# A change to a kernel

A Trainium2 kernel in raw Bass. Each change is traced through the code before it is run; then its result is given, and at the end why.

## The inputs

From the reference program:

~~~python
kernel_name = 'mk_seq_postln_d1_jaxref_r4_920df3'
_drawn_inputs = setup_inputs
def setup_inputs(seed: int=0):
    np.random.seed(seed)
    _w = jnp.asarray
    def _L0_attn_setup():
        import jax, jax.numpy as jnp
        import numpy as np
        B, T, C, H = (2, 512, 256, 16)
        HS = C // H
        def _rope_cos_sin(t, hs):
            pos = jnp.arange(t, dtype=jnp.float32)[:, None]
            i = jnp.arange(1, hs // 2 + 1, dtype=jnp.float32)[None]
            theta = 1.0 / 10000.0 ** (2.0 * (i - 1.0) / hs)
            ang = pos * theta
            return (jnp.cos(ang), jnp.sin(ang))
        def _apply_rope(u, cos, sin):
            u2 = u.reshape(*u.shape[:-1], HS // 2, 2)
            x0, x1 = (u2[..., 0], u2[..., 1])
            c = cos[None, None]
            s = sin[None, None]
            r0 = x0 * c - x1 * s
            r1 = x0 * s + x1 * c
            return jnp.stack([r0, r1], axis=-1).reshape(u.shape)
        key = jax.random.key(seed)
        ks = jax.random.split(key, 5)
        return {'x': jax.random.normal(ks[0], (B, T, C), dtype=jnp.float32), 'W_qkv': jax.random.normal(ks[1], (C, 3 * C), dtype=jnp.float32) * 0.02, 'b_qkv': jax.random.normal(ks[2], (3 * C,), dtype=jnp.float32) * 0.02, 'W_proj': jax.random.normal(ks[3], (C, C), dtype=jnp.float32) * 0.02, 'b_proj': jax.random.normal(ks[4], (C,), dtype=jnp.float32) * 0.02}
    _L0_attn_in = _L0_attn_setup()
    def _L0_ffn_setup():
        import jax, jax.numpy as jnp
        import numpy as np
        B, S, D = (4, 512, 256)
        E = 8
        DFF = 1024
        CAP_FACTOR = 1.25
        key = jax.random.key(seed)
        ks = jax.random.split(key, 4)
        std_gate = float(np.sqrt(0.1 / D))
        inputs = jax.random.normal(ks[0], (B, S, D), dtype=jnp.float32)
        gate_w = jax.random.normal(ks[1], (E, D), dtype=jnp.float32) * std_gate
        w1 = jax.random.normal(ks[2], (E, D, DFF), dtype=jnp.float32) * (1.0 / np.sqrt(D))
        b1 = jnp.zeros((E, DFF), dtype=jnp.float32)
        w2 = jax.random.normal(ks[3], (E, DFF, D), dtype=jnp.float32) * (1.0 / np.sqrt(DFF))
        b2 = jnp.zeros((E, D), dtype=jnp.float32)
        return {'inputs': inputs, 'gate_w': gate_w, 'w1': w1, 'b1': b1, 'w2': w2, 'b2': b2}
    _L0_ffn_in = _L0_ffn_setup()
    _d = {'L0_attn_x': _L0_attn_in['x'], 'L0_attn_W_qkv': _L0_attn_in['W_qkv'], 'L0_attn_b_qkv': _L0_attn_in['b_qkv'], 'L0_attn_W_proj': _L0_attn_in['W_proj'], 'L0_attn_b_proj': _L0_attn_in['b_proj'], 'L0_ffn_gate_w': _L0_ffn_in['gate_w'], 'L0_ffn_w1': _L0_ffn_in['w1'], 'L0_ffn_b1': _L0_ffn_in['b1'], 'L0_ffn_w2': _L0_ffn_in['w2'], 'L0_ffn_b2': _L0_ffn_in['b2']}
    _x0 = _d['L0_attn_x']
    _d['L0_attn_x'] = jax.random.normal(jax.random.fold_in(jax.random.key(seed), 1), (2, 2048, 256), dtype=_x0.dtype)
    del _x0
    return _d
def setup_inputs(seed=0):
    import zlib
    import numpy as np
    out = dict(_drawn_inputs(seed))
    spreads = {'L0_ffn_b1': (0.0, 0.569), 'L0_ffn_b2': (0.0, 0.406)}
    factors = {'L0_attn_W_qkv': 6.14, 'L0_attn_b_qkv': 4.281, 'L0_attn_W_proj': 3.342}
    for name, (base, spread) in spreads.items():
        noise = np.random.default_rng([zlib.crc32(name.encode()), seed]).standard_normal(out[name].shape)
        drawn = base * np.exp(spread * noise) if base else spread * noise
        out[name] = jnp.asarray(drawn.astype(out[name].dtype))
    for name, factor in factors.items():
        out[name] = (out[name] * factor).astype(out[name].dtype)
    return out
~~~

## The kernel

This version passes the check below. Parts that the changes do not touch are left out, as marked.

~~~python
import math
from contextlib import ExitStack
import numpy as np
import concourse.bass as bass
from concourse import mybir
F32 = mybir.dt.float32
BF16 = mybir.dt.bfloat16
I32 = mybir.dt.int32
U32 = mybir.dt.uint32
ALU = mybir.AluOpType
ACT = mybir.ActivationFunctionType
AX = mybir.AxisListType
P = 128
B, T, C, H = 2, 2048, 256, 16
HS = C // H
KT = C // P
E, DFF = 8, 1024
CAP = math.ceil(1.25 * B * T / E)
CHUNK = 512
NCH = T // CHUNK
TPC = CHUNK // P
# ... lines 22 to 32 left out
VW = 2 * HS
LOWEST = -3.0e38
def in_register(engine, value):
    return value if isinstance(value, int) else engine.to_reg(value)
def project_qkv(nc, x, wqk, wv, bqk, bv2, rope_cos, rope_sin, ident, no_rows, pieces_d, v_d, slots_d):
    with ExitStack() as ctx:
        def sb(name, shape, dt=F32):
            return ctx.enter_context(nc.sbuf_tensor(name, shape, dt))
        def ps(name, shape, dt=F32):
            return ctx.enter_context(nc.psum_tensor(name, shape, dt))
        def sem(name):
            return ctx.enter_context(nc.semaphore(name))
        wqk_s = sb("wqk_s", [P, KT, 2 * C])
        wv_s = sb("wv_s", [P, KT, C])
# ... lines 47 to 50 left out
        id_s = sb("p1_id", [P, P])
        xin = [sb(f"xin{i}", [P, TPC, C]) for i in range(2)]
        xT = [sb(f"xT{i}", [P, KT, CHUNK]) for i in range(2)]
# ... lines 54 to 61 left out
        psT = ps("psT", [P, KT, CHUNK])
        psP = ps("psP", [P, QKG, CHUNK])
        psV = ps("psV", [P, TPC, C])
# ... lines 65 to 90 left out
        def _(sp):
# ... lines 92 to 105 left out
            sp.dma_start(id_s[:], ident).then_inc(id_loaded, 16)
# ... lines 107 to 133 left out
        def _(pe):
            pe.wait_ge(id_loaded, 16)
            def turn(b, c):
                i, n = c % 2, NCH * b + c
                pe.wait_ge(x_loaded[i], 16 * (2 * b + c // 2 + 1))
                pe.wait_ge(xT_ready, 1 + KT * n)
                for kt in range(KT):
                    for t in range(TPC):
                        last = nc.tensor.transpose(psT[:, kt, t * P:(t + 1) * P],
                                                   xin[i][:, t, kt * P:(kt + 1) * P], id_s[:])
                last.then_inc(x_turned[i], 1)
            def project_qk(b, c):
                i, n = c % 2, NCH * b + c
                pe.wait_ge(xT_ready, 1 + KT * (n + 1))
                pe.wait_ge(raw_ready, 1 + QKG * n)
                for g in range(QKG):
                    for kt in range(KT):
                        last = nc.tensor.matmul(psP[:, g, :], wqk_s[:, kt, g * P:(g + 1) * P], xT[i][:, kt, :],
                                                start=(kt == 0), stop=(kt == KT - 1))
                    last.then_inc(qk_projected, 1)
            def project_v(b, c):
                i, n = c % 2, NCH * b + c
                pe.wait_ge(v_ready, 1 + 2 * n)
                for t in range(TPC):
                    for kt in range(KT):
                        last = nc.tensor.matmul(psV[:, t, :], xT[i][:, kt, t * P:(t + 1) * P], wv_s[:, kt, :],
                                                start=(kt == 0), stop=(kt == KT - 1))
                    if t % 2:
                        last.then_inc(v_projected, 1)
# ... lines 163 to 177 left out
        def _(act):
            def turn(b, c):
                i = c % 2
                act.wait_ge(x_turned[i], 1 + 2 * b + c // 2 + 1)
                for kt in range(KT):
                    nc.scalar.activation(xT[i][:, kt, :], psT[:, kt, :], ACT.Copy).then_inc(xT_ready, 1)
# ... lines 184 to 188 left out
            def cut_hi(b, c, g):
# ... lines 190 to 193 left out
                nc.scalar.activation(hi[i][:, g, :], raw[i][:, g, :], ACT.Copy).then_inc(hi_ready, 1)
            def cut_mid(b, c, g):
                i, n = c % 2, NCH * b + c
                act.wait_ge(rest_ready, QKG * n + g + 1)
                nc.scalar.activation(mid[i][:, g, :], rots[i][:, g, :], ACT.Copy).then_inc(mid_ready, 1)
# ... lines 199 to 218 left out
        def _(dve):
# ... lines 220 to 224 left out
            def rope(b, c, g):
# ... lines 226 to 234 left out
                nc.vector.tensor_tensor(rots[i][:, g, :], rot[i][:, g, :], sin_s[:, cols],
                                        ALU.mult).then_inc(rot_scaled, 1)
                dve.wait_ge(cos_scaled, done)
                dve.wait_ge(rot_scaled, done)
                nc.vector.tensor_tensor(raw[i][:, g, :], xcos[i][:, g, :], rots[i][:, g, :],
                                        ALU.add).then_inc(roped, 1)
# ... lines 241 to 246 left out
            with dve.Fori(0, B) as b:
                for c in range(NCH):
# ... lines 249 to 251 left out
                    for half in range(2):
                        dve.wait_ge(v_projected, 2 * (NCH * b + c) + half + 1)
                        tiles = slice(2 * half, 2 * half + 2)
                        nc.vector.tensor_tensor(vt[c % 2][:, tiles, :, 0:HS],
                                                psV[:, tiles, :].rearrange("p t (h d) -> p t h d", d=HS),
                                                bv_s[:].rearrange("p t (h d) -> p t h d", d=HS),
                                                ALU.add).then_inc(v_ready, 1)
# ... lines 259 to 261 left out
        def _(pool):
            def scale_cos(b, c, g):
# ... lines 264 to 267 left out
                nc.gpsimd.tensor_tensor(xcos[i][:, g, :], raw[i][:, g, :], cos_s[:, cols],
                                        ALU.mult).then_inc(cos_scaled, 1)
# ... lines 270 to 289 left out
MAXJOBS = [(i, t, j, min(CHUNK, (i + 1) * P - t * CHUNK), t == i // TPC)
# ... lines 291 to 295 left out
def max_plan():
    steps = range(FIRST_MAX, END_MAX)
    width = [CHUNK - STEPS[n][2] for n in steps]
    total, jobs = sum(width), [w for *_, w, _ in MAXJOBS]
    plan, m, seen = {}, 0, 0
    for n, w in zip(steps, width):
        seen += w
        start = m
        while m < NMAX and sum(jobs[:m + 1]) <= seen / total * sum(jobs) + 1e-6:
# ... lines 305 to 309 left out
def attention(nc, pieces_d, v_d, causal, ident16, o_d):
    with ExitStack() as ctx:
# ... lines 312 to 328 left out
        scores = [ctx.enter_context(nc.psum_tensor(f"scores{p}", [P, 2, CHUNK], F32)) for p in range(2)]
        ring = [ctx.enter_context(nc.psum_tensor(f"ring{i}", [P, CHUNK], F32)) for i in range(3)]
        out_p = ctx.enter_context(nc.psum_tensor("out_p", [P, CHUNK], F32))
# ... lines 332 to 351 left out
        def _(sp):
            for semaphore in primed:
                sp.sem_inc(semaphore, 1)
            def load_chunk(b, g, i, c):
                cols = slice(c * CHUNK, (c + 1) * CHUNK)
                for r, (qp, kp) in enumerate(TERMS):
                    rows = slice(r * HS, (r + 1) * HS)
                    for stack, side, piece in ((q_stack, 0, qp), (k_stack, 1, kp)):
                        sp.dma_start(stack[i][rows, :, cols],
# ... lines 361 to 405 left out
        def _(pe):
            def score_step(u, i, n, after=()):
                c, kb, off = STEPS[n]
                for p in range(2):
                    pe.wait_ge(exp_done[p], NSTEP * u + n)
                    for hh in range(2):
                        j = 2 * p + hh
                        last = nc.tensor.matmul(scores[p][:, hh, off:CHUNK],
# ... lines 414 to 416 left out
                    last.then_inc(scores_ready[p], 1)
                    if after:
                        after[p]()
            def pv_step(u, i, n):
# ... lines 421 to 427 left out
                for j in range(HPU):
                    last = nc.tensor.matmul(out_p[j * VW:(j + 1) * VW, off:CHUNK],
                                            v_s[i][:, kb, j * VW:(j + 1) * VW], probs[n % 2][:, j, off:CHUNK],
                                            start=(kb == 0), stop=(n == LAST[c]))
                last.then_inc(pv_done[n % 2], 1)
            def max_job(u, i, m):
                qt, t, j, w, _ = MAXJOBS[m]
                if not (isinstance(u, int) and u == 0 and m < 3):
# ... lines 436 to 483 left out
        def _(act):
# ... lines 485 to 492 left out
            def copy_o(u, c):
# ... lines 494 to 496 left out
                nc.scalar.activation(o_s[c % 2][:], out_p[:], ACT.Copy).then_inc(o_copied, 1)
# ... lines 498 to 511 left out
        def _(dve):
# ... lines 513 to 515 left out
            def read_max(u, m):
                qt, t, j, w, diag = MAXJOBS[m]
                out = part_max[:, qt, j, t:t + 1]
                if diag:
# ... lines 520 to 523 left out
                    if not (isinstance(u, int) and u == 0 and m < 4):
                        dve.wait_ge(ring_read, read)
                    nc.vector.tensor_tensor_reduce(out=scratch[:, j, 0:w], in0=ring[m % 3][:, 0:w],
                                                   in1=mask_s[:, CHUNK - w:CHUNK], scale=1.0, scalar=LOWEST,
                                                   op0=ALU.add, op1=ALU.max, accum_out=out).then_inc(ring_read, 1)
                else:
                    dve.wait_ge(ring_full, NRING * u + m + 1)
                    nc.vector.tensor_reduce(out, ring[m % 3][:, 0:w], axis=AX.X, op=ALU.max).then_inc(ring_read, 1)
            def fold_maxima(u):
                dve.wait_ge(ring_read, NRING * u + NMAX)
                nc.vector.tensor_reduce(row_max[:].rearrange("p j i -> p i j"), part_max[:], axis=AX.X,
                                        op=ALU.max).then_inc(fold, 1)
                dve.wait_ge(fold, N_FOLD * u + 1)
                nc.vector.tensor_scalar(max_pieces[:, :, 0, :], row_max[:], -1.0, None, ALU.mult).then_inc(fold, 1)
                dve.wait_ge(fold, N_FOLD * u + 2)
                nc.vector.scalar_tensor_tensor(max_rest[:], row_max[:], -1.0, max_pieces[:, :, 0, :],
                                               ALU.mult, ALU.subtract).then_inc(fold, 1)
# ... lines 541 to 559 left out
        def _(pool):
            for i in range(2):
                nc.gpsimd.memset(k_stack[i][SROWS:KROWS], 1.0).then_inc(ones_set, 1)
            with pool.Fori(0, UNITS) as u:
                for d, n in enumerate(DIAG):
# ... lines 565 to 570 left out
                    nc.gpsimd.affine_select(out=block_, in_=block_, compare_op=ALU.is_ge, fill=0.0, base=0,
                                            pattern=[[0, HPU], [1, P]], channel_multiplier=-1).then_inc(masked, 1)
RW = C + 4
PROB, TOKEN = C, C + 1
NOWHERE = 1.0e6
TILES = B * T // P
NBLK = CAP // P
FT = DFF // P
assert CAP == NBLK * P
def project_and_gate(nc, x, o_d, wproj, bproj, gate, ident, before, ones, prefer, slot_base, tok0, slots_d, out_d):
    with ExitStack() as ctx:
        def sb(name, shape, dt=F32):
            return ctx.enter_context(nc.sbuf_tensor(name, shape, dt))
        def ps(name, shape, dt=F32):
            return ctx.enter_context(nc.psum_tensor(name, shape, dt))
        def sem(name):
            return ctx.enter_context(nc.semaphore(name))
        wproj_s = sb("wproj_s", [P, KT, C])
        bproj_s = sb("bproj_s", [P, C])
        gate_s = sb("gate_s", [P, KT, E])
        id_s = sb("p3_id", [P, P])
        before_s = sb("before_s", [P, P], BF16)
        ones_s = sb("ones_s", [P, P], BF16)
        prefer_s = sb("prefer_s", [P, TPC, E])
        slot_base_s = sb("slot_base_s", [P, TPC, E])
        token_s = sb("token_s", [P, TPC])
        eps_s = sb("eps_s", [P, 1])
        primer = sb("p3_primer", [2, P])
        count_s = sb("count_s", [P, E])
        o_s = [sb(f"p3_o{i}", [P, NG, CHUNK]) for i in range(2)]
        x_s = [sb(f"p3_x{i}", [P, TPC, C]) for i in range(2)]
        xb = [sb(f"xb{i}", [P, TPC, C]) for i in range(2)]
        rden = [sb(f"rden{i}", [P, H]) for i in range(2)]
        y_s = [sb(f"y_s{i}", [P, H, HS]) for i in range(2)]
        yT = [sb(f"yT{i}", [P, KT, P]) for i in range(2)]
        res = [sb(f"res{i}", [P, TPC, C]) for i in range(2)]
        stats = [sb(f"stats{i}", [P, 6]) for i in range(2)]
        mv = [sb(f"mv{i}", [P, TPC, 2]) for i in range(2)]
        std = [sb(f"std{i}", [P, TPC]) for i in range(2)]
        rstd = [sb(f"rstd{i}", [P, TPC]) for i in range(2)]
        var1 = [sb(f"var1_{i}", [P, TPC]) for i in range(2)]
        var2 = [sb(f"var2_{i}", [P, TPC]) for i in range(2)]
        std2 = [sb(f"std2_{i}", [P, TPC]) for i in range(2)]
        rstd2 = [sb(f"rstd2_{i}", [P, TPC]) for i in range(2)]
        rows = [sb(f"rows{i}", [P, TPC, RW]) for i in range(2)]
        plain = [sb(f"plain{i}", [P, TPC, C]) for i in range(2)]
        x1T = sb("x1T", [P, KT, CHUNK])
        top = sb("top", [P, TPC])
        shifted = sb("shifted", [P, TPC, E])
        wanted = sb("wanted", [P, TPC, E])
        best = sb("best", [P, TPC])
        onehot = sb("onehot", [P, TPC, E], BF16)
        expd = sb("expd", [P, TPC, E])
        total = sb("total", [P, TPC])
        rank_all = sb("rank_all", [P, TPC, E])
        rank_own = sb("rank_own", [P, TPC, E])
        rank = sb("rank", [P, TPC])
        base_own = sb("base_own", [P, TPC, E])
        slot0 = sb("slot0", [P, TPC])
        dropped = sb("dropped", [P, TPC])
# ... lines 631 to 637 stand in the diff
        logits = psL[:, 0:TPC * E].rearrange("p (t e) -> p t e", e=E)
        ranks = psL[:, 64:64 + TPC * E].rearrange("p (t e) -> p t e", e=E)
        counts = psL[:, 128:128 + E]
        w_loaded = sem("w3_loaded")
        set_up = sem("set_up")
        loaded = [sem(f"loaded{i}") for i in range(2)]
        o_turned = sem("o_turned")
        y_ready = sem("y_ready")
        y_turned = sem("y_turned")
        yT_ready = sem("yT_ready")
        projected = sem("projected")
        xb_ready = sem("xb_ready")
        res_ready = sem("res_ready")
        den_ready = sem("den_ready")
        stat_ready = sem("stat_ready")
        mv_ready = sem("mv_ready")
        std_ready = sem("std_ready")
        rstd_ready = sem("rstd_ready")
        var_step = sem("var_step")
        std2_ready = sem("std2_ready")
        rstd2_ready = sem("rstd2_ready")
        rows_ready = sem("rows_ready")
        plain_ready = sem("plain_ready")
        plain_stored = [sem(f"plain_stored{i}") for i in range(2)]
        x1_turned = sem("x1_turned")
        x1T_ready = sem("x1T_ready")
        logits_ready = sem("logits_ready")
        gate_step = sem("gate_step")
        shifted_ready = sem("shifted_ready")
        exp_ready = sem("exp_ready")
        onehot_ready = sem("onehot_ready")
        ranks_ready = sem("ranks_ready")
        slots_ready = sem("slots_ready")
# ... lines 671 to 686 stand in the diff
            def load_two_ahead(n, i):
                turned, summed = in_register(sp, TPC * (n + 1)), in_register(sp, n + 1)
                sp.wait_ge(w_loaded, 16 * (n_w - 1))
                sp.wait_ge(o_turned, turned)
                sp.wait_ge(xb_ready, summed)
                load(n + 2, i)
            def store(n, i):
                done = in_register(sp, 1 + TPC * (n + 1))
                sp.wait_ge(w_loaded, 16 * (n_w - 1))
# ... lines 696 to 701 stand in the diff
                for i in (1, 0):
                    n = 2 * k + 2 - i
                    load_two_ahead(n, i)
                    store(n - 1, 1 - i)
            load_two_ahead(NC3 - 3, 1)
            for n in range(NC3 - 4, NC3):
                store(n, n % 2)
            for i in range(2):
                sp.wait_ge(plain_stored[i], 1 + 16 * NC3 // 2)
        @block.tensor
        def _(pe):
            pe.wait_ge(w_loaded, 16 * (n_w - 1))
            def turn_o(n, i, h, t):
                if t == 0:
                    pe.wait_ge(loaded[i], 32 * (h + 1))
                pe.wait_ge(y_ready, 1 + TPC * n + t)
                for g in range(NG):
# ... lines 719 to 733 stand in the diff
                    last = nc.tensor.matmul(psC[t % 2][:, 0:C], yT[t % 2][:, kt, :], wproj_s[:, kt, :],
                                            start=(kt == 0), stop=(kt == KT - 1))
                last.then_inc(projected, 1)
            def turn_x1(n, i):
                pe.wait_ge(rows_ready, TPC * (n + 1))
                for kt in range(KT):
                    for t in range(TPC):
                        last = nc.tensor.transpose(psD[:, kt, t * P:(t + 1) * P],
                                                   rows[i][:, t, kt * P:(kt + 1) * P], id_s[:])
                last.then_inc(x1_turned, 1)
            def gate_logits(n):
                pe.wait_ge(x1T_ready, KT * (n + 1))
                pe.wait_ge(slots_ready, 1 + n)
                for t in range(TPC):
                    for kt in range(KT):
                        last = nc.tensor.matmul(logits[:, t, :], x1T[:, kt, t * P:(t + 1) * P], gate_s[:, kt, :],
                                                start=(kt == 0), stop=(kt == KT - 1))
                last.then_inc(logits_ready, 1)
            def rank_chunk(n):
                pe.wait_ge(onehot_ready, n + 1)
                nc.tensor.matmul(ranks[:], before_s[:], onehot[:], start=True, stop=False)
                for t in range(TPC - 1):
                    later = TPC - 1 - t
                    nc.tensor.matmul(ranks[:, t + 1:TPC, :], ones_s[:],
                                     onehot[:, t:t + 1, :].to_broadcast([P, later, E]),
                                     start=False, stop=(t == TPC - 2))
                for t in range(TPC):
                    last = nc.tensor.matmul(counts, ones_s[:], onehot[:, t, :], start=(t == 0), stop=(t == TPC - 1))
                last.then_inc(ranks_ready, 1)
# ... lines 763 to 782 stand in the diff
            both(NC3 - 1, 1, NC3 // 2 - 1)
            turn_x1(NC3 - 1, 1)
            gate_logits(NC3 - 1)
            rank_chunk(NC3 - 1)
        @block.scalar
        def _(act):
            act.wait_ge(w_loaded, 16 * (n_w - 1))
# ... lines 790 to 796 stand in the diff
                act.wait_ge(var_step, 2 * (n + 1))
                nc.scalar.activation(std2[i][:], var2[i][:], ACT.Sqrt, bias=eps_s[:]).then_inc(std2_ready, 1)
            def copy_x1T(n):
                act.wait_ge(x1_turned, n + 1)
                for kt in range(KT):
                    nc.scalar.activation(x1T[:, kt, :], psD[:, kt, :], ACT.Copy).then_inc(x1T_ready, 1)
# ... lines 803 to 822 stand in the diff
            deviations(0, 0)
            with act.Fori(0, NC3 // 2 - 1) as k:
                both(2 * k + 1, 1, k)
# ... lines 826 to 832 stand in the diff
            nc.vector.memset(eps_s[:], EPS).then_inc(set_up, 1)
            nc.vector.memset(count_s[:], 0.0).then_inc(set_up, 1)
            for i in range(2):
                nc.vector.memset(rows[i][:, :, C:RW], 0.0).then_inc(set_up, 1)
            dve.wait_ge(set_up, 4)
            dve.wait_ge(w_loaded, 16 * (n_w - 1))
            def normalise(n, t):
                m = TPC * n + t
                heads = psA[t % 2][:].rearrange("p (h w) -> p h w", w=VW)
                dve.wait_ge(o_turned, m + 1)
                nc.vector.reciprocal(rden[t % 2][:], heads[:, :, HS]).then_inc(den_ready, 1)
                dve.wait_ge(den_ready, m + 1)
                nc.vector.tensor_tensor(y_s[t % 2][:], heads[:, :, 0:HS],
                                        rden[t % 2][:].unsqueeze(2).to_broadcast([P, H, HS]),
                                        ALU.mult).then_inc(y_ready, 1)
            def residual(n, i, t):
                m = TPC * n + t
                dve.wait_ge(projected, m + 1)
                if t == 0:
                    dve.wait_ge(xb_ready, n + 1)
                nc.vector.tensor_tensor(res[i][:, t, :], psC[t % 2][:, 0:C], xb[i][:, t, :],
                                        ALU.add).then_inc(res_ready, 1)
                dve.wait_ge(res_ready, 1 + m + 1)
                nc.vector.bn_stats(stats[t % 2][:], res[i][:, t, :]).then_inc(stat_ready, 1)
                done = in_register(dve, m + 1)
                dve.wait_ge(set_up, 4)
                dve.wait_ge(stat_ready, done)
                nc.vector.bn_aggr(mv[i][:, t, :], stats[t % 2][:]).then_inc(mv_ready, 1)
            def norm_chunk(n, i, h):
                dve.wait_ge(std_ready, n + 1)
                dve.wait_ge(mv_ready, TPC * (n + 1))
                nc.vector.reciprocal(rstd[i][:], std[i][:]).then_inc(rstd_ready, 1)
                dve.wait_ge(rstd_ready, n + 1)
                nc.vector.tensor_tensor(var1[i][:], mv[i][:, :, 1], rstd[i][:], ALU.mult).then_inc(var_step, 1)
                dve.wait_ge(var_step, 2 * n + 1)
                nc.vector.tensor_tensor(var2[i][:], var1[i][:], rstd[i][:], ALU.mult).then_inc(var_step, 1)
                dve.wait_ge(rows_sent[i], 16 + 16 * TPC * h)
                if not (isinstance(n, int) and n == 0):
                    dve.wait_ge(plain_ready, 1 + TPC * (n - 1))
                for t in range(TPC):
                    nc.vector.tensor_scalar(rows[i][:, t, 0:C], res[i][:, t, :], mv[i][:, t, 0:1],
                                            rstd[i][:, t:t + 1], ALU.subtract, ALU.mult).then_inc(rows_ready, 1)
# ... lines 875 to 930 stand in the diff
                both(2 * k + 1, 1, k)
                both(2 * k + 2, 0, k + 1)
            both(NC3 - 1, 1, NC3 // 2 - 1)
            norm_plain(NC3 - 1, 1)
            choose(NC3 - 1)
            place(NC3 - 1, 1)
        @block.gpsimd
        def _(pool):
            for i in range(2):
                nc.gpsimd.dma_start(primer[i:i + 1, :], ident[i:i + 1, :]).then_inc(rows_sent[i], 16)
            pool.wait_ge(w_loaded, 16 * (n_w - 1))
            def add_bias(n, i, h):
                pool.wait_ge(loaded[i], 32 * (h + 1))
                if not (isinstance(n, int) and n == 0):
                    pool.wait_ge(res_ready, 1 + TPC * (n - 1))
                nc.gpsimd.tensor_tensor(xb[i][:], x_s[i][:], bproj_s[:].unsqueeze(1).to_broadcast([P, TPC, C]),
                                        ALU.add).then_inc(xb_ready, 1)
            def send(n, i):
                done = in_register(pool, 1 + (n + 1))
                pool.wait_ge(w_loaded, 16 * (n_w - 1))
                pool.wait_ge(slots_ready, done)
                for t in range(TPC):
                    nc.gpsimd.indirect_dma_start(
                        slots_d, bass.IndirectOffsetOnAxis(ap=slot[i][:, t:t + 1], axis=0),
                        rows[i][:, t, :], None, bounds_check=E * CAP - 1, oob_is_err=False,
                    ).then_inc(rows_sent[i], 16)
            add_bias(0, 0, 0)
            add_bias(1, 1, 0)
            with pool.Fori(0, NC3 // 2 - 1) as k:
                add_bias(2 * k + 2, 0, k + 1)
                send(2 * k, 0)
                add_bias(2 * k + 3, 1, k + 1)
                send(2 * k + 1, 1)
            for n in (NC3 - 2, NC3 - 1):
                send(n, n % 2)
            for i in range(2):
                pool.wait_ge(rows_sent[i], 16 + 16 * TPC * NC3 // 2)
def experts(nc, slots_d, w1, b1, w2, b2, ident, out_d):
    with ExitStack() as ctx:
        def sb(name, shape, dt=F32):
            return ctx.enter_context(nc.sbuf_tensor(name, shape, dt))
        def ps(name, shape, dt=F32):
            return ctx.enter_context(nc.psum_tensor(name, shape, dt))
        def sem(name):
            return ctx.enter_context(nc.semaphore(name))
        id_s = sb("p4_id", [P, P])
        eps_s = sb("p4_eps", [P, 1])
        primer = sb("p4_primer", [2, P])
        w1_s = [sb(f"w1_s{i}", [P, KT, DFF]) for i in range(2)]
        w2_s = [sb(f"w2_s{i}", [P, FT, C]) for i in range(2)]
        b1_s = [sb(f"b1_s{i}", [P, FT]) for i in range(2)]
        b2_s = [sb(f"b2_s{i}", [P, C]) for i in range(2)]
        xe = [sb(f"xe{i}", [P, NBLK, RW]) for i in range(2)]
        token = [sb(f"token{i}", [P, NBLK], U32) for i in range(2)]
        xeT = [sb(f"xeT{i}", [P, NBLK * KT, P]) for i in range(2)]
        hT = sb("hT", [P, FT, CAP])
        eo = [sb(f"eo{i}", [P, C]) for i in range(2)]
        z = [sb(f"z{i}", [P, C]) for i in range(2)]
        stats = [sb(f"p4_stats{i}", [P, 6]) for i in range(2)]
# ... lines 990 to 993 left out
        psX = [ps(f"psX{i}", [P, CHUNK]) for i in range(2)]
        psH = [ps(f"psH{i}", [P, CHUNK]) for i in range(4)]
        psY = [ps(f"psY{i}", [P, CHUNK]) for i in range(2)]
        PARTS = [(0, 3), (3, NBLK)]
        PAIRS = [(blk, kt) for blk in range(NBLK) for kt in range(KT)]
# ... lines 999 to 1002 left out
        w_loaded = [sem(f"p4_w{i}") for i in range(2)]
# ... lines 1004 to 1020 left out
        def _(sp):
            def load_weights(e, i):
                for dst, src in ((w1_s, w1), (b1_s, b1), (w2_s, w2)):
                    sp.dma_start(dst[i][:], src[e]).then_inc(w_loaded[i], 16)
# ... lines 1025 to 1027 left out
            sp.dma_start(id_s[:], ident).then_inc(const_loaded, 16)
# ... lines 1029 to 1031 left out
            with sp.Fori(0, E // 2 - 1) as k:
# ... lines 1033 to 1039 left out
        def _(pe):
            def turn(e, i, uses):
                pe.wait_ge(xe_loaded[i], 32 * uses)
                for s, group in enumerate(TURNS):
                    if not (isinstance(e, int) and e == 0 and s < 2):
                        pe.wait_ge(xeT_ready, NT * e + s - 1)
                    for at, (blk, kt) in enumerate(group):
                        last = nc.tensor.transpose(psX[s % 2][:, at * P:(at + 1) * P],
                                                   xe[i][:, blk, kt * P:(kt + 1) * P], id_s[:])
                    last.then_inc(turned, 1)
            def up(e, i, uses):
                xv = xeT[i][:].rearrange("p (b k) q -> p b k q", k=KT)
                pe.wait_ge(w_loaded[i], 48 * uses)
                pe.wait_ge(xeT_ready, NT * (e + 1))
                for ft in range(FT):
# ... lines 1055 to 1058 left out
                    for part, (b0, b1_) in enumerate(PARTS):
                        for kt in range(KT):
                            last = nc.tensor.matmul(psH[2 * (ft % 2) + part][:, 0:(b1_ - b0) * P],
                                                    w1_s[i][:, kt, ft * P:(ft + 1) * P], xv[:, b0:b1_, kt, :],
                                                    start=(kt == 0), stop=(kt == KT - 1))
                        last.then_inc(h_ready, 1)
            def down(e, i):
                pe.wait_ge(relu_done, 2 * FT * (e + 1))
                for blk in range(NBLK):
                    n = NBLK * e + blk
                    if not (isinstance(e, int) and e == 0 and blk < 1):
                        pe.wait_ge(eo_ready, n - 1)
                    for ft in range(FT):
                        last = nc.tensor.matmul(psY[blk % 2][:, 0:C], hT[:, ft, blk * P:(blk + 1) * P],
                                                w2_s[i][:, ft, :], start=(ft == 0), stop=(ft == FT - 1))
                    last.then_inc(y_done, 1)
# ... lines 1075 to 1079 left out
            with pe.Fori(0, E // 2 - 1) as k:
# ... lines 1081 to 1085 left out
            up(E - 1, 1, E // 2)
            down(E - 1, 1)
        @block.scalar
        def _(act):
            def take_turn(e, i):
                for s, group in enumerate(TURNS):
                    act.wait_ge(turned, NT * e + s + 1)
                    nc.scalar.activation(xeT[i][:, 4 * s:4 * s + len(group), :].rearrange("p a q -> p (a q)"),
                                         psX[s % 2][:, 0:len(group) * P], ACT.Copy).then_inc(xeT_ready, 1)
# ... lines 1095 to 1110 left out
            with act.Fori(0, E // 2 - 1) as k:
# ... lines 1112 to 1116 left out
            relu(E - 1, 1)
            deviation(E - 1)
        @block.vector
        def _(dve):
            nc.vector.memset(eps_s[:], EPS).then_inc(eps_set, 1)
            def combine(e, i, blk, uses):
                n, h = NBLK * e + blk, blk % 2
                dve.wait_ge(y_done, n + 1)
                nc.vector.tensor_tensor(eo[h][:], psY[h][:, 0:C], b2_s[i][:], ALU.add).then_inc(eo_ready, 1)
                dve.wait_ge(eo_ready, n + 1)
                nc.vector.scalar_tensor_tensor(z[h][:], eo[h][:], xe[i][:, blk, PROB:PROB + 1],
                                               xe[i][:, blk, 0:C], ALU.mult, ALU.add).then_inc(z_ready, 1)
# ... lines 1129 to 1134 left out
            def norm(e, i, blk):
                n, h = NBLK * e + blk, blk % 2
                dve.wait_ge(std_ready, n + 1)
                nc.vector.reciprocal(rstd[h][:], std[h][:]).then_inc(rstd_ready, 1)
                dve.wait_ge(rstd_ready, n + 1)
                nc.vector.tensor_scalar(fin[i][:, blk, :], z[h][:], mv[h][:, 0:1], rstd[h][:, 0:1],
                                        ALU.subtract, ALU.mult).then_inc(fin_ready, 1)
            def expert(e, i, uses):
                dve.wait_ge(xe_loaded[i], 32 * uses)
                dve.wait_ge(sent[i], 16 + 16 * NBLK * (uses - 1))
                nc.vector.tensor_copy(token[i][:], xe[i][:, :, TOKEN]).then_inc(token_ready, 1)
# ... lines 1146 to 1152 left out
            with dve.Fori(0, E // 2) as k:
# ... lines 1154 to 1156 left out
        def _(pool):
            for i in range(2):
                nc.gpsimd.dma_start(primer[i:i + 1, :], ident[i:i + 1, :]).then_inc(sent[i], 16)
            with pool.Fori(0, E // 2) as k:
                for i in range(2):
                    e = 2 * k + i
                    pool.wait_ge(token_ready, e + 1)
                    for blk in range(NBLK):
# ... lines 1165 to 1167 left out
                        nc.gpsimd.indirect_dma_start(
                            out_d, bass.IndirectOffsetOnAxis(ap=token[i][:, blk:blk + 1], axis=0),
                            fin[i][:, blk, :], None, bounds_check=B * T - 1, oob_is_err=False,
                        ).then_inc(sent[i], 16)
            for i in range(2):
                pool.wait_ge(sent[i], 16 + 16 * NBLK * (E // 2))
def constants():
# ... lines 1175 to 1183 left out
    no_row[:, TOKEN] = NOWHERE
    eye = np.eye(P, dtype=np.float32)
    return {
# ... lines 1187 to 1190 left out
        "ident": eye,
        "ident16": eye.astype(bf),
        "before": (row[:, None] < row[None]).astype(bf),
        "ones16": np.ones((P, P), bf),
        "prefer": np.broadcast_to((E - np.arange(E)).astype(np.float32), (P, TPC, E)).copy(),
        "slot_base": np.broadcast_to((CAP * np.arange(E)).astype(np.float32), (P, TPC, E)).copy(),
        "tok0": (row[:, None] + P * np.arange(TPC)[None]).astype(np.float32),
    }
def program(nc, a, out, scratch):
    x = a["x"].rearrange("b (c t p) d -> b c p t d", t=TPC, p=P)
    pieces, v, o, slots = scratch
    project_qkv(nc, x, a["wqk"].rearrange("(k p) n -> p k n", p=P), a["wv"].rearrange("(k p) n -> p k n", p=P),
                a["bqk"], a["bv2"], a["rope_cos"], a["rope_sin"], a["ident"],
                a["no_row"].unsqueeze(1).to_broadcast([P, E * NBLK, RW]),
# ... lines 1205 to 1209 left out
    project_and_gate(nc, x.rearrange("b c p t d -> (b c) p t d"), o.rearrange("n g p q -> n p g q"),
                     a["wproj"].rearrange("(k p) n -> p k n", p=P), a["bproj"],
                     a["gate"].rearrange("(k p) e -> p k e", p=P), a["ident"], a["before"], a["ones16"],
                     a["prefer"], a["slot_base"], a["tok0"], slots,
                     out.rearrange("b (c t p) d -> (b c) p t d", t=TPC, p=P))
    experts(nc, slots.rearrange("(e n p) w -> e p n w", e=E, p=P), a["w1"].rearrange("e (k p) n -> e p k n", p=P),
            a["b1"], a["w2"].rearrange("e (f p) n -> e p f n", p=P),
            a["b2"], a["ident"], out.rearrange("b t d -> (b t) d"))
def kernel(L0_attn_x, L0_attn_W_qkv, L0_attn_b_qkv, L0_attn_W_proj, L0_attn_b_proj, L0_ffn_gate_w,
# ... lines 1219 to 1223 left out
    arrays = {
# ... lines 1225 to 1229 left out
        "wproj": np.asarray(L0_attn_W_proj),
        "bproj": np.broadcast_to(np.asarray(L0_attn_b_proj), (P, C)),
        "gate": np.asarray(L0_ffn_gate_w).T,
        "w1": np.asarray(L0_ffn_w1), "b1": np.asarray(L0_ffn_b1).reshape(E, FT, P).transpose(0, 2, 1), "w2": np.asarray(L0_ffn_w2),
        "b2": np.broadcast_to(np.asarray(L0_ffn_b2)[:, None, :], (E, P, C)),
# ... lines 1235 to 1240 left out
    scratch = [nc.dram_tensor(n, s, dt, kind="Internal").ap() for n, s, dt in (
        ("pieces_d", [B, NPIECE, 2 * C, T], BF16), ("v_d", [B, T, H * VW], F32),
        ("o_d", [B * NCH, NG, P, CHUNK], F32), ("slots_d", [E * CAP, RW], F32))]
    program(nc, a, out, scratch)
    return run_bass_kernel_spmd(nc, [arrays], core_ids=[0]).results[0]["out"]
~~~

## The check

Each version is built for the chip and then run in the instruction-level simulator with its race detector on. The run must end, and the outputs must be finite and agree with the reference within bounds. A version can fail by a data race, a semaphore race, a deadlock, NaN or inf, wrong values, a read of memory that it has not written, or a refusal by the build. The simulator fills memory that was never written with NaN and refuses most reads of bytes that still belong to an earlier tile.

## Change 1, to the kernel above

~~~diff
--- before.py
+++ after.py
@@ -631,7 +631,7 @@
         slot1 = sb("slot1", [P, TPC])
         slot = [sb(f"slot_index{i}", [P, TPC], U32) for i in range(2)]
         psA = [ps(f"psA{i}", [P, CHUNK]) for i in range(2)]
-        psB = ps("psB", [P, KT, P])
+        psB = ps("psB", [P, 2, KT, P])
         psC = [ps(f"psC{i}", [P, CHUNK]) for i in range(2)]
         psD = ps("psD", [P, KT, CHUNK])
         psL = ps("psL", [P, CHUNK])
@@ -671,16 +671,13 @@
         rows_sent = [sem(f"rows_sent{i}") for i in range(2)]
         NC3 = B * NCH
         n_w = 10
-        N_GATE = 16
+        N_GATE = 15
         primed = (plain_ready, *plain_stored, res_ready, slots_ready, yT_ready, y_ready)
         block = ctx.enter_context(nc.Block())
         @block.sync
         def _(sp):
             for semaphore in primed:
                 sp.sem_inc(semaphore, 1)
-            for dst, src in ((id_s, ident), (wproj_s, wproj), (bproj_s, bproj), (gate_s, gate), (before_s, before),
-                             (ones_s, ones), (prefer_s, prefer), (slot_base_s, slot_base), (token_s, tok0)):
-                sp.dma_start(dst[:], src).then_inc(w_loaded, 16)
             def load(n, i):
                 sp.dma_start(o_s[i][:], o_d[n]).then_inc(loaded[i], 16)
                 sp.dma_start(x_s[i][:], x[n]).then_inc(loaded[i], 16)
@@ -696,6 +693,9 @@
                 sp.wait_ge(plain_ready, done)
                 sp.dma_start(out_d[n], plain[i][:]).then_inc(plain_stored[i], 16)
             load(0, 0)
+            for dst, src in ((id_s, ident), (bproj_s, bproj), (wproj_s, wproj), (gate_s, gate), (before_s, before),
+                             (ones_s, ones), (prefer_s, prefer), (slot_base_s, slot_base), (token_s, tok0)):
+                sp.dma_start(dst[:], src).then_inc(w_loaded, 16)
             load(1, 1)
             load_two_ahead(0, 0)
             with sp.Fori(0, NC3 // 2 - 2) as k:
@@ -719,15 +719,18 @@
                     last = nc.tensor.transpose(psA[t % 2][:, g * P:(g + 1) * P], o_s[i][:, g, t * P:(t + 1) * P],
                                                id_s[:])
                 last.then_inc(o_turned, 1)
-            def project(n, t):
+            def turn_y(n, t):
                 m = TPC * n + t
                 pe.wait_ge(y_ready, 1 + m + 1)
-                pe.wait_ge(yT_ready, 1 + m)
+                if not (isinstance(m, int) and m == 0):
+                    pe.wait_ge(yT_ready, 1 + m - 1)
                 for kt in range(KT):
-                    last = nc.tensor.transpose(psB[:, kt, :],
+                    last = nc.tensor.transpose(psB[:, t % 2, kt, :],
                                                y_s[t % 2][:].rearrange("p h d -> p (h d)")[:, kt * P:(kt + 1) * P],
                                                id_s[:])
                 last.then_inc(y_turned, 1)
+            def project(n, t):
+                m = TPC * n + t
                 pe.wait_ge(yT_ready, 1 + m + 1)
                 pe.wait_ge(res_ready, 1 + m)
                 for kt in range(KT):
@@ -763,20 +766,27 @@
             def both(n, i, h):
                 turn_o(n, i, h, 0)
                 turn_o(n, i, h, 1)
-                project(n, 0)
+                turn_y(n, 0)
                 turn_x1(n - 1, 1 - i)
                 turn_o(n, i, h, 2)
+                turn_y(n, 1)
+                project(n, 0)
+                turn_o(n, i, h, 3)
+                turn_y(n, 2)
                 project(n, 1)
                 gate_logits(n - 1)
-                turn_o(n, i, h, 3)
+                turn_y(n, 3)
                 project(n, 2)
+                project(n, 3)
                 rank_chunk(n - 1)
-                project(n, 3)
             turn_o(0, 0, 0, 0)
             for t in range(TPC):
                 if t + 1 < TPC:
                     turn_o(0, 0, 0, t + 1)
-                project(0, t)
+                turn_y(0, t)
+                if t:
+                    project(0, t - 1)
+            project(0, TPC - 1)
             with pe.Fori(0, NC3 // 2 - 1) as k:
                 both(2 * k + 1, 1, k)
                 both(2 * k + 2, 0, k + 1)
@@ -790,7 +800,7 @@
             act.wait_ge(set_up, 2)
             def copy_yT(n, t):
                 act.wait_ge(y_turned, TPC * n + t + 1)
-                nc.scalar.activation(yT[t % 2][:], psB[:], ACT.Copy).then_inc(yT_ready, 1)
+                nc.scalar.activation(yT[t % 2][:], psB[:, t % 2], ACT.Copy).then_inc(yT_ready, 1)
             def deviations(n, i):
                 act.wait_ge(mv_ready, TPC * (n + 1))
                 nc.scalar.activation(std[i][:], mv[i][:, :, 1], ACT.Sqrt, bias=eps_s[:]).then_inc(std_ready, 1)
@@ -803,20 +813,22 @@
             def exponentials(n):
                 act.wait_ge(shifted_ready, n + 1)
                 nc.scalar.activation(expd[:], shifted[:], ACT.Exp).then_inc(exp_ready, 1)
-            def plain_rows(n, i, h):
-                act.wait_ge(rstd2_ready, n + 1)
-                act.wait_ge(plain_stored[i], 1 + 16 * h)
-                for t in range(TPC):
+            def plain_rows(n, i, h, tiles):
+                if tiles[0] == 0:
+                    act.wait_ge(rstd2_ready, n + 1)
+                    act.wait_ge(plain_stored[i], 1 + 16 * h)
+                for t in tiles:
                     nc.scalar.activation(plain[i][:, t, :], rows[i][:, t, 0:C], ACT.Copy,
                                          scale=rstd2[i][:, t:t + 1]).then_inc(plain_ready, 1)
             def both(n, i, h_before):
                 copy_yT(n, 0)
                 copy_x1T(n - 1)
                 copy_yT(n, 1)
+                plain_rows(n - 1, 1 - i, h_before, (0, 1))
                 copy_yT(n, 2)
+                plain_rows(n - 1, 1 - i, h_before, (2, 3))
+                copy_yT(n, 3)
                 exponentials(n - 1)
-                copy_yT(n, 3)
-                plain_rows(n - 1, 1 - i, h_before)
                 deviations(n, i)
             for t in range(TPC):
                 copy_yT(0, t)
@@ -826,7 +838,7 @@
                 both(2 * k + 2, 0, k)
             both(NC3 - 1, 1, NC3 // 2 - 1)
             copy_x1T(NC3 - 1)
-            plain_rows(NC3 - 1, 1, NC3 // 2 - 1)
+            plain_rows(NC3 - 1, 1, NC3 // 2 - 1, range(TPC))
             exponentials(NC3 - 1)
         @block.vector
         def _(dve):
@@ -875,56 +887,66 @@
             def norm_plain(n, i):
                 dve.wait_ge(std2_ready, n + 1)
                 nc.vector.reciprocal(rstd2[i][:], std2[i][:]).then_inc(rstd2_ready, 1)
-            def then(n, step, instruction):
+            def step(n, k, instruction):
                 instruction.then_inc(gate_step, 1)
-                dve.wait_ge(gate_step, N_GATE * n + step)
+            def wait_step(n, k):
+                dve.wait_ge(gate_step, N_GATE * n + k)
             def per_tile(ap):
                 return ap.unsqueeze(2).to_broadcast([P, TPC, E])
             def choose(n):
                 dve.wait_ge(logits_ready, n + 1)
-                then(n, 1, nc.vector.tensor_reduce(top[:], logits, axis=AX.X, op=ALU.max))
+                step(n, 1, nc.vector.tensor_reduce(top[:], logits, axis=AX.X, op=ALU.max))
+                wait_step(n, 1)
                 nc.vector.tensor_tensor(shifted[:], logits, per_tile(top[:]), ALU.subtract).then_inc(shifted_ready, 1)
                 dve.wait_ge(shifted_ready, n + 1)
-                then(n, 2, nc.vector.scalar_tensor_tensor(wanted[:], shifted[:], 0.0, prefer_s[:],
+                step(n, 2, nc.vector.scalar_tensor_tensor(wanted[:], shifted[:], 0.0, prefer_s[:],
                                                           ALU.is_equal, ALU.mult))
-                then(n, 3, nc.vector.tensor_reduce(best[:], wanted[:], axis=AX.X, op=ALU.max))
+                wait_step(n, 2)
+                step(n, 3, nc.vector.tensor_reduce(best[:], wanted[:], axis=AX.X, op=ALU.max))
+                wait_step(n, 3)
                 nc.vector.tensor_tensor(onehot[:], wanted[:], per_tile(best[:]), ALU.is_equal).then_inc(onehot_ready, 1)
             def place(n, i):
+                dve.wait_ge(onehot_ready, n + 1)
+                step(n, 4, nc.vector.tensor_tensor(base_own[:], onehot[:], slot_base_s[:], ALU.mult))
                 dve.wait_ge(exp_ready, n + 1)
-                then(n, 4, nc.vector.tensor_reduce(total[:], expd[:], axis=AX.X, op=ALU.add))
-                then(n, 5, nc.vector.reciprocal(rows[i][:, :, PROB], total[:]))
-                then(n, 6, nc.vector.tensor_copy(rows[i][:, :, TOKEN], token_s[:]))
-                then(n, 7, nc.vector.tensor_scalar(token_s[:], token_s[:], float(CHUNK), None, ALU.add))
-                dve.wait_ge(onehot_ready, n + 1)
-                then(n, 8, nc.vector.tensor_tensor(base_own[:], onehot[:], slot_base_s[:], ALU.mult))
-                then(n, 9, nc.vector.tensor_reduce(slot0[:], base_own[:], axis=AX.X, op=ALU.add))
+                step(n, 5, nc.vector.tensor_reduce(total[:], expd[:], axis=AX.X, op=ALU.add))
+                wait_step(n, 4)
+                step(n, 6, nc.vector.tensor_reduce(slot0[:], base_own[:], axis=AX.X, op=ALU.add))
+                wait_step(n, 5)
+                step(n, 7, nc.vector.reciprocal(rows[i][:, :, PROB], total[:]))
                 dve.wait_ge(ranks_ready, n + 1)
-                then(n, 10, nc.vector.tensor_tensor(rank_all[:], ranks, count_s[:].unsqueeze(1).to_broadcast([P, TPC, E]),
-                                                    ALU.add))
-                then(n, 11, nc.vector.tensor_tensor(count_s[:], counts, count_s[:], ALU.add))
-                then(n, 12, nc.vector.tensor_tensor(rank_own[:], rank_all[:], onehot[:], ALU.mult))
-                then(n, 13, nc.vector.tensor_reduce(rank[:], rank_own[:], axis=AX.X, op=ALU.add))
-                then(n, 14, nc.vector.tensor_scalar(dropped[:], rank[:], float(CAP), NOWHERE, ALU.is_ge, ALU.mult))
-                then(n, 15, nc.vector.tensor_tensor(slot1[:], slot0[:], rank[:], ALU.add))
-                then(n, 16, nc.vector.tensor_tensor(slot1[:], slot1[:], dropped[:], ALU.add))
-                nc.vector.tensor_copy(slot[i][:], slot1[:]).then_inc(slots_ready, 1)
+                step(n, 8, nc.vector.tensor_tensor(rank_all[:], ranks, count_s[:].unsqueeze(1).to_broadcast([P, TPC, E]),
+                                                   ALU.add))
+                step(n, 9, nc.vector.tensor_copy(rows[i][:, :, TOKEN], token_s[:]))
+                wait_step(n, 8)
+                step(n, 10, nc.vector.tensor_tensor(rank_own[:], rank_all[:], onehot[:], ALU.mult))
+                step(n, 11, nc.vector.tensor_tensor(count_s[:], counts, count_s[:], ALU.add))
+                wait_step(n, 10)
+                step(n, 12, nc.vector.tensor_reduce(rank[:], rank_own[:], axis=AX.X, op=ALU.add))
+                wait_step(n, 12)
+                step(n, 13, nc.vector.tensor_scalar(dropped[:], rank[:], float(CAP), NOWHERE, ALU.is_ge, ALU.mult))
+                step(n, 14, nc.vector.tensor_tensor(slot1[:], slot0[:], rank[:], ALU.add))
+                step(n, 15, nc.vector.tensor_scalar(token_s[:], token_s[:], float(CHUNK), None, ALU.add))
+                wait_step(n, 15)
+                nc.vector.tensor_tensor(slot[i][:], slot1[:], dropped[:], ALU.add).then_inc(slots_ready, 1)
             def both(n, i, h):
                 normalise(n, 0)
                 norm_plain(n - 1, 1 - i)
                 normalise(n, 1)
+                normalise(n, 2)
                 residual(n, i, 0)
-                normalise(n, 2)
+                normalise(n, 3)
                 residual(n, i, 1)
                 choose(n - 1)
-                normalise(n, 3)
                 residual(n, i, 2)
                 residual(n, i, 3)
                 place(n - 1, 1 - i)
                 norm_chunk(n, i, h)
             normalise(0, 0)
+            normalise(0, 1)
             for t in range(TPC):
-                if t + 1 < TPC:
-                    normalise(0, t + 1)
+                if t + 2 < TPC:
+                    normalise(0, t + 2)
                 residual(0, 0, t)
             norm_chunk(0, 0, 0)
             with dve.Fori(0, NC3 // 2 - 1) as k:
~~~

### Trace

1. Hunks in order.
- `psB` becomes `[P, 2, KT, P]`.
- `N_GATE` 16 to 15.
- Nine weight DMAs (`w_loaded`) move behind `load(0, 0)`; `bproj_s` and `wproj_s` swap places.
- `project` splits into `turn_y` (writes `psB[:, t % 2, kt, :]`, `yT_ready` wait one lower) and `project` (matmuls into `psC`).
- PE `both` and prologue reordered.
- `copy_yT` reads `psB[:, t % 2]`.
- `plain_rows` takes a tile list; ACT `both` reordered.
- `then` splits into `step` and `wait_step`; `place` reordered, writing `slot[i]` (U32) by `tensor_tensor`.
- DVE `both` and prologue reordered.

2. PSUM space. `psB` is 2·2·128 fp32 = 512 values = 2048 bytes per partition, against 1024 before. `psA` 2 banks, `psC` 2, `psD` 2, `psL` 1, `psB` one bank's worth: 16384 bytes, exactly the 8 banks. Every tensor is a multiple of 2 KiB, so all fit only bank-aligned. Both halves of `psB`, bytes 0-1023 and 1024-2047, then lie in one bank, on all 128 partitions.

3. `psB` accesses. `yT_ready` is primed to 1, and copy j raises it to j + 2. `turn_y` for m waits `yT_ready >= 1 + m - 1 = m`, which is met once copy m-2 has completed. The old wait `1 + m` needed copy m-1. Copy m-2 is the last reader of the same half, so the bytes are safe. Is the bank safe? Copy m-1 reads the other half of the same bank, and must not overlap the transposes of m.

4. Prologue on PE: `turn_o(0)`, `turn_o(1)`, `turn_y(0,0)`, `turn_o(2)`, `turn_y(0,1)`, `project(0,0)`, `turn_o(3)`, `turn_y(0,2)`, and so on.
- `turn_y(0,0)` raises `y_turned` to 1. ACT passes `act.wait_ge(y_turned, 1)` and reads `psB[:, 0]`.
- `turn_o(0,0,0,2)` waits `y_ready >= 3`, meaning `normalise(0,1)`. DVE runs `normalise(0, 0)`, `normalise(0, 1)` with waits on `o_turned` and `den_ready` only, nothing from ACT.
- `turn_y(0,1)`, m = 1, waits `y_ready >= 3` and `yT_ready >= 1`. The primer meets the second.
- PE therefore writes `psB[:, 1, kt, :]` with nothing ordering it against ACT's read of `psB[:, 0]`. The wait `yT_ready >= 1 + m + 1 = 2` stands in `project(0,0)`, which is issued after `turn_y(0,1)`.
The Trainium skill, PSUM — Partial Sum Buffer, states that a TensorE write and a ScalarE read on one bank × quadrant collide even at disjoint columns, and that guards must go by bank. This is an unordered pair in one bank, on the first chunk.

5. Later trips. `turn_y(0,2)`, m = 2, waits `yT_ready >= 2` (copy 0); the preceding `project(0,0)` also waits only 2. Copy 1 is unordered with it. In `both(1)`, `turn_y(1,1)`, m = 5, waits 5 (copy 3) while copy 4 may run; DVE's `normalise(1,1)` follows `norm_plain(0)`, which needs only `deviations(0,0)`, issued before copy 4. At the end, m = 31 waits 31 (copy 29); `project(7,1)` gives 31 as well, and `gate_logits` waits `x1T_ready`, raised ahead of copy 29. Copy 30 stays free. Only t = 0 of each chunk is covered, by `project(n-1, 3)` waiting for copy m-1.

6. Moved weight loads. Every consumer still waits `w_loaded >= 16 * (n_w - 1)` = 144 = nine DMAs of 16, the full count. `loaded[i]` waits remain 32 per pair of loads. The swap changes nothing that a partial count could expose.

7. `yT[t % 2]` reuse. Copy m overwrites what `project(m-2)` read. PE issues `project(m-2)` before `turn_y(m)` in both orders, and copy m waits on `y_turned` from that `turn_y`. The Trainium skill, TensorE: Matmul & The Clock Gate, states matmuls start and end in program order, and a transpose is a matmul. Closed.

8. `y_s` and `psA`. `normalise(m)` overwrites `y_s[t % 2]`, read by `turn_y(m-2)`, and waits `o_turned >= m + 1`. `turn_o(n,2)` follows `turn_y(n,0)`, `turn_o(n,3)` follows `turn_y(n,1)`, and `turn_o(n,0)` follows all of chunk n-1. `turn_o(m)` waits `y_ready >= 1 + m`, so `normalise(m-1)` is done before `psA` is rewritten. `psC` keeps `res_ready >= 1 + m`.

9. Deadlock walk of `both(n)`. DVE `normalise(n,2)` needs `turn_o(n,2)`, behind `turn_x1(n-1)`, which needs `norm_chunk(n-1)`, already issued. `residual(n,0)` needs `project(n,0)`, which needs copy (n,0). `normalise(n,3)` needs `turn_o(n,3)`, needing `normalise(n,2)`. `choose(n-1)` needs `gate_logits(n-1)`: `copy_x1T(n-1)` and `place(n-2)` are earlier. `residual(n,2)` needs copy (n,2), behind `plain_rows(.., (0, 1))`, which needs `norm_plain(n-1)`, early. `place(n-1)` needs `exponentials(n-1)` after copy (n,3), and `rank_chunk(n-1)` after `project(n,3)`, which needs `residual(n,2)`, issued before `place`. Prologue: `normalise(0,3)` precedes `residual(0,0,1)` and needs `turn_o(3)`, behind `project(0,0)` (primed `res_ready`). No cycle forms.

10. `gate_step` count. `choose` gives steps 1-3, `place` steps 4-15: 15 per chunk, equal to `N_GATE`. All increments come from DVE. Reads: step 6 after `wait_step(4)`, step 7 after 5, step 10 after 8, step 12 after 10, step 13 after 12, the final add after 15. Step 14 reads `slot0` (step 6), covered by the wait for 12. Step 11 overwrites `count_s` after the wait for 8; step 15 overwrites `token_s` after the wait for 12, past step 9. `ranks_ready` precedes step 8. Whether a VectorE `tensor_tensor` may write U32 from fp32 inputs, the Trainium skill does not say; values stay below 2^24 (`slot0` plus rank plus 1.0e6).

11. `psL` bank. `rank_chunk(n-1)` waits `onehot_ready`, after `choose` read `logits`; `gate_logits` waits `slots_ready`, after `place` read `ranks`. `plain_rows` still raises `plain_ready` four times per chunk, in tile order, with the `plain_stored` wait ahead of tile 0.

12. Weighing. Space fits to the byte, counts agree, no wait cycle appears. The U32 output is an open legality question, with no printed line showing a refusal. The missing order of steps 4 and 5 exists on every schedule: transposes into `psB[:, 1]` against ACT's copy of `psB[:, 0]`, one bank, first met at m = 1. The forecast is a data race by PSUM bank conflict.

Verdict before the run: it fails with a data race (chance of passing: 12 in 100).

### Result

The version failed with a data race.

~~~text
PsumBankConflict: PSUM bank conflict (core 0): PE WRITE(psB) and the earlier Activation READ(psB) both use PSUM bank 2, partitions 0-31, and nothing orders them: the earlier instruction is Activation instruction #785 and engine PE is only synchronized with Activation instructions through #784.
Prior Instruction I-8593 : ACT Activation wait:S[y_turned]>=1 out=[dt.float32@yT0_set:[[256, 128], [1, 256]]] in=[dt.float32@psB_set:[[512, 128], [1, 256]], 0, 1, 0] func=ActivationFunctionType.Copy  update:S[yT_ready]++1
Current Instruction I-8237 :  PE Matmult wait:S[yT_ready]>=1 out=[dt.float32@psB_set+256:[[512, 128], [1, 128]]] in=[dt.float32@p3_id_set:[[128, 128], [1, 128]], dt.float32@y_s1_set:[[256, 128], [1, 128]]] start_tensor_calc=True stop_tensor_calc=True is_transpose=True tile_size=(128, 128) tile_position=(0, 0) 
~~~

## Trying a fix

Step 4 found this fault. The Matmult writing `psB_set+256` is the first transpose of `turn_y(0,1)`, whose wait is `yT_ready` >= 1; Activation instruction #785, waiting `y_turned` >= 1, is `copy_yT(0,0)`. Both halves share bank 2, so the transpose must await copy m-1.

~~~diff
--- before.py
+++ after.py
@@ -723,6 +723,5 @@
                 m = TPC * n + t
                 pe.wait_ge(y_ready, 1 + m + 1)
-                if not (isinstance(m, int) and m == 0):
-                    pe.wait_ge(yT_ready, 1 + m - 1)
+                pe.wait_ge(yT_ready, 1 + m)
                 for kt in range(KT):
                     last = nc.tensor.transpose(psB[:, t % 2, kt, :],
~~~

Primer 1 plus copies 0 to m-1 gives 1 + m, so every transpose now follows all earlier copies out of the `psB` bank. PSUM stays at eight banks, and the reordered engines stay as they are. Each awaited copy needs only transposes issued earlier, and `plain_rows` before copy (n,2) needs the early `norm_plain(n-1)`, so no wait cycle appears. The remaining risks are the U32 result of `tensor_tensor` and the thinned `gate_step` waits, which recount cleanly. Chance of passing: 87 in 100.

The patched version passed the check.

The run bears out the restored wait `1 + m`, and shows no second fault behind the first; the patched version was not run on a chip. The patch cures the fault and gives up the overlap of transposes into one half of `psB` with the copy of the other, so the second half buys nothing now. The forecast's "needs only transposes issued earlier" is too narrow: copy (n,0) also stands behind `deviations(n-1)`, which waits for `mv_ready` and `var_step` from DVE.

## Why change 1 failed

The Trainium skill, PSUM — Partial Sum Buffer, gives the rule: two engines on one bank × quadrant must be ordered, even at disjoint columns. That page reports a collision error and wrong reads on trn2, so on a chip the copy can read wrong values when the two overlap in time. Before the change, `pe.wait_ge(yT_ready, 1 + m)` kept each transpose behind copy m-1.

The trace in hindsight. Step 4 decided it, with the bank arithmetic of step 2: it named the pair in the message and the wait met by the primer. The further unordered pairs of step 5 (m = 2, 5, 31) recount correctly but were not reported, since the check stopped at m = 1; the restored wait closes them in the patched version. Step 10's doubt is settled for the build and the simulator: the patched version keeps the `tensor_tensor` into the U32 `slot[i]`. It also keeps the reorderings of steps 6 to 11. Step 2's bank alignment was inferred from the sum; the message confirms one bank.

To carry over. When a PSUM tensor is double-buffered and the writer's wait is loosened by one, compute the bytes of both halves: if they share a 2 KiB bank in any 32-partition quadrant, the TensorE write and the other half's read on another engine must still be ordered.
